# A change to a kernel

A Trainium2 kernel in raw Bass. Each change is traced through the code before it is run; then its result is given, and at the end why.

## The inputs

From the reference program:

~~~python
kernel_name = 'mk_xattn_ffn_d1_seqx_r4_d366f7'
~~~

The reference program's inputs, by name, type and shape:

~~~text
x: float32 [2, 1024, 256]
ctx_1024: float32 [2, 77, 256]
L0_xattn_ln_m_g: float32 [256]
L0_xattn_ln_m_b: float32 [256]
L0_xattn_ln_l_g: float32 [256]
L0_xattn_ln_l_b: float32 [256]
L0_xattn_Wq: float32 [256, 1024]
L0_xattn_Wkv: float32 [256, 2048]
L0_xattn_Wout: float32 [1024, 256]
L0_ffn_group_centroids: float32 [8, 256]
L0_ffn_expert_centroids: float32 [32, 256]
L0_ffn_bias: float32 [32]
L0_ffn_wg: float32 [32, 256, 512]
L0_ffn_wu: float32 [32, 256, 512]
L0_ffn_wd: float32 [32, 512, 256]
L0_ffn_sg: float32 [256, 512]
L0_ffn_su: float32 [256, 512]
L0_ffn_sd: float32 [512, 256]
~~~

## The kernel

This version passes the check below. Parts that the changes do not touch are left out, as marked.

~~~python
from contextlib import ExitStack
import concourse.bass as bass
from concourse import mybir
F32 = mybir.dt.float32
F32R = mybir.dt.float32r
I32 = mybir.dt.int32
U32 = mybir.dt.uint32
ALU = mybir.AluOpType
ACT = mybir.ActivationFunctionType
AX = mybir.AxisListType
P = 128
class Chain:
    def __init__(self, eng, sem):
        self.eng, self.sem, self.n = eng, sem, 0
    def done(self, ins):
        self.n += 1
        ins.then_inc(self.sem, 1)
    def wait(self):
        self.eng.wait_ge(self.sem, self.n)
QUADS = 4
KEY_TILES = 9
TURNS = 8
TURNS_B = TURNS // 2
GROUPS = 4
GT = 4
LAST_D = QUADS - 1
LAST_T = TURNS - 1
FILLS = 5
SCATTERS = GT * 4
WPIECES = 3
HIDS = 4
MAX_STEPS = 6
KEY_PIECES = 3
def turn_slots():
    slots = []
    for d in range(QUADS):
# ... lines 37 to 60 left out
        after = {(0, 1): own_max[1:2],
                 (0, 4): own_max[4:5],
                 (0, 6): own_max[5:],
                 (0, 8): [own("row", d, 1), next_max[0], old("sum", prev)],
                 (1, 1): [],
                 (1, 2): [old("norm", prev), next_max[1]],
# ... lines 67 to 89 left out
        for h in range(2):
            for kt in range(KEY_TILES):
                slots.append([own("st", d, h, kt)] + ([own("add", d, h, kt)] if kt else []) + after.get((h, kt), []))
# ... lines 93 to 132 stand in the diff
              ("lo", "k", 0, 0), ("hi", "q", 0, 0, (0, 1)), ("hi", "q", 0, 0, (2, 3)), ("zc",), ("k", 0, 2),
              ("lo", "q", 0, 0), ("hi", "k", 0, 2, (0, 1)), ("k", 0, 1), ("lo", "k", 0, 2), ("bstat", 0),
              ("hi", "k", 0, 1, (0, 1)), ("bstat", 1), ("lo", "k", 0, 1), ("max", 0, 0, 0), ("v", 0, 0),
              ("max", 0, 0, 1), ("max", 0, 0, 2), ("v", 0, 1), ("max", 0, 0, 3), ("max", 0, 0, 4), ("v", 0, 2),
              ("max", 0, 0, 5), ("neg", 0, 0), ("row", 0, 0)]
    plan = [(ev, 0) for ev in before]
    slots, extra = turn_slots(), extra_events()
    ahead = [ev for slot in slots for ev, back in slot if back == -1]
# ... lines 141 to 168 stand in the diff
              wg, wu, wd, sg, su, sd, out):
    B, S, D = x.shape
    CT = ctx_in.shape[1]
# ... lines 172 to 175 left out
    DT = D // P
    QT_N = S // P
    NT = B * QT_N
    NTOK = B * S
    KEYS = S + CT
    KT_N = QT_N + 1
    G, E = group_c.shape[0], expert_c.shape[0]
    TOPG, TOPK = G // 2, 4
    PER_G = E // G
    HID = wg.shape[2]
    HT = HID // P
    CAP = max(1, int(NTOK / E * TOPK * 1.25))
    CAP_TILES = [(c, min(P, CAP - c)) for c in range(0, CAP, P)]
    CTL = len(CAP_TILES)
    SLOTS = E * CAP
    RW = D + 16
    TOK, GATES, IDS = D, D + 1, D + 1 + TOPK
    EPS = 1e-5
    GE = G + E
    FP = 64
    FJ = CAP // FP
    GTOK = GT * P
    PLAN = whole_plan()
    SCORES = [ev for ev, T in PLAN if ev[0] == "st" and T == 0]
    JOB, HI_N = {}, {}
    jobs = 0
    for ev, T in PLAN:
        if ev[0] in JOB_KINDS:
            JOB[ev, T] = jobs
            jobs += 1
        if ev[0] == "down":
            for i in range(4):
                JOB["y", ev[1], i] = jobs
                jobs += 1
# ... lines 210 to 215 stand in the diff
    NCHUNK = NTOK // 512
    O_T = QUADS
    MAX_T = O_T * 2 * MAX_STEPS
# ... lines 219 to 224 left out
    xslots = nc.dram_tensor("x_slots", [SLOTS + NTOK * TOPK, RW], F32, kind="Internal").ap()
# ... lines 226 to 228 left out
    with ExitStack() as stack:
        def sb(name, shape, dt=F32):
            return stack.enter_context(nc.sbuf_tensor(name, shape, dt))
# ... lines 232 to 238 stand in the diff
        mask4 = sb("mask4", [P, 4, P])
        W = DT * HID
        R_KV = 2 * DT * B * KEYS
# ... lines 242 to 244 left out
        R_VALS = 2 * KT_N * 512
        arena = sb("arena", [P, R_VALS + 2 * KT_N * P + DT * 3 * P + 6 * 512])
        def carver(mem, start=0):
            at = [start]
# ... lines 249 to 276 left out
        ws_hi, ws_lo = ([[arena_r[:, lo:lo + W] for lo in slot] for slot in at] for at in (at_hi, at_lo))
# ... lines 278 to 280 left out
        assert 2 * HT * 512 == 4 * S and 2 * DT * CAP <= 2 * DT * 2 * P + 2 * P
        carve = carver(arena)
        w_raw = [carve(3 * W) for _ in range(2)]
# ... lines 284 to 289 stand in the diff
        def gate_up(pieces, i):
# ... lines 291 to 299 stand in the diff
        def h_tile(t):
            return h_row[t // GT][:, t % GT, 0:D]
        route = sb("route", [P, GT * (GE + 3 * E + G)])
        carve = carver(route)
        sc = carve(GT * GE, "p (t g) -> p t g", t=GT)
        masked, chosen, before = (carve(GT * E, "p (t e) -> p t e", t=GT) for _ in range(3))
        gmask = carve(GT * G, "p (t g) -> p t g", t=GT)
        fill = route[0:FP, 0:2 * RW].rearrange("p (j d) -> p j d", j=2)
        z_two = route[:, 0:2 * D].rearrange("p (t d) -> p t d", t=2)
        ident = sb("ident", [P, P])
        lower = sb("lower", [P, P])
        ones = sb("ones", [P, P])
# ... lines 312 to 318 stand in the diff
        mv = sb("mv", [P, NT + B, 2])
        cstats = sb("cstats", [CT, B, 6])
        std = sb("std", [P, NT + B])
# ... lines 322 to 328 stand in the diff
        top8i = sb("top8i", [P, NT, 8], U32)
        topf = sb("topf", [P, NT, TOPK])
        posk = sb("posk", [P, NT, TOPK])
        keep = sb("keep", [P, NT, TOPK])
        dropslot = sb("dropslot", [P, NT, TOPK])
        slot = sb("slot", [P, NT, TOPK], I32)
# ... lines 335 to 348 left out
        ps_t = [stack.enter_context(nc.psum_tensor(f"ps_t{i}", [P, 512], F32)) for i in range(2)]
# ... lines 350 to 353 left out
        small_in, wout_in, w_in = (sem(n) for n in ("small_in", "wout_in", "w_in"))
        init_out, xslots_out, final_out = (sem(n) for n in ("init_out", "xslots_out", "final_out"))
        fill_ready = sem("fill_ready")
        ew_in, down_in = ([sem(f"{name}{i}") for i in range(2)] for name in ("ew_in", "down_in"))
# ... lines 358 to 367 left out
        job_free = [sem(f"job_free{i}") for i in range(2)]
        var_ready, std_ready, z_ready, zt_ready = (sem(n) for n in ("var_ready", "std_ready", "z_ready", "zt_ready"))
# ... lines 370 to 375 left out
        o_ready, o_free, o_normed = (sem(n) for n in ("o_ready", "o_free", "o_normed"))
        h_ready, h_hi, chosen_ready, gate_in, gate_exp, slots_ready = (
            sem(n) for n in ("h_ready", "h_hi", "chosen_ready", "gate_in", "gate_exp", "slots_ready"))
        w_hi_done, w_lo_done, xe_hi_done = (sem(n) for n in ("w_hi_done", "w_lo_done", "xe_hi_done"))
# ... lines 380 to 388 left out
        def bank_free(eng, j, more=0):
            eng.wait_ge(job_free[j % 2], j // 2 + 1 + more)
        def job_done(eng, j, more=0):
            eng.wait_ge(job_free[j % 2], j // 2 + 2 + more)
        def job_filled(eng, j, more=0):
            eng.wait_ge(job_ready[j % 2], j // 2 + 1 + more)
        def pair_of(T, pp):
            return 2 * (T % TURNS_B) + pp
        block = stack.enter_context(nc.Block())
        @block.sync
        def _(sp):
# ... lines 400 to 406 stand in the diff
            sp.dma_start(cen[0:G, :], group_c).then_inc(small_in, 16)
            sp.dma_start(cen[G:GE, :], expert_c).then_inc(small_in, 16)
            sp.dma_start(bias_bc[:, :], e_bias.partition_broadcast(P)).then_inc(small_in, 16)
            def load_pair(hp):
                for i, (w, col) in enumerate(((Wq, 0), (Wkv, 0), (Wkv, INNER))):
                    sp.dma_start(w_hp[:, :, i, :],
                                 w[:, hp * P + col:(hp + 1) * P + col].rearrange("(k p) n -> p k n", p=P))\
                      .then_inc(w_in, 16)
# ... lines 415 to 421 stand in the diff
                                 w).then_inc(ew_in[slot], 16)
            def load_down(slot, w):
                sp.dma_start(down_of(w_raw[slot][:, 2 * W:3 * W]), w).then_inc(down_in[slot], 16)
            def of_expert(w, e):
                return w[bass.ds(e, 1)].rearrange("o (k p) n -> p (o k) n", p=P)
            for n, (ev, T) in enumerate(PLAN):
                if ev[0] == "k" and ev[2] == 1 and (T or ev[1]):
                    pp = ev[1]
                    sp.wait_ge(pair_hi, max(HI_N[("k", pp, i), T] for i in range(3)))
# ... lines 431 to 436 left out
                    load_pair(pair_of(nxt // 2, nxt % 2))
                if ev[0] == "fill":
# ... lines 439 to 452 stand in the diff
                    load_down(1, of_expert(wd, 0))
                if ev[0] == "accout":
# ... lines 455 to 457 left out
                    sp.dma_start(acc[c * 512:(c + 1) * 512, :].rearrange("(t p) d -> p t d", p=P),
                                 x_sb[:, c * 4:c * 4 + 4, :]).then_inc(acc_in, 16)
            sp.wait_ge(xslots_out, 16 * NT * TOPK)
# ... lines 461 to 489 left out
        def _(pool):
# ... lines 491 to 528 left out
            for ev, T in PLAN:
# ... lines 530 to 541 left out
                if kind == "add":
                    _, d, h, kt = ev
                    rows = P if kt < QT_N else CT
                    pool.wait_ge(exp_done, exp_of(T, d, h, kt))
                    total = rowsum[0:rows, d % 2, h, :]
                    if kt > 1:
                        pool.wait_ge(added, add_of(T, d, h, kt - 1))
                    pool.tensor_tensor(total, probsT[0:rows, h, 0, :] if kt == 1 else total, probsT[0:rows, h, kt, :],
                                       ALU.add).then_inc(added, 1)
                if kind == "norm":
# ... lines 552 to 561 stand in the diff
                        pool.wait_ge(slots_ready, g + 1)
                        if g == 0:
                            pool.wait_ge(init_out, 32 * FJ)
                    t, k = i // TOPK, i % TOPK
                    pool.indirect_dma_start(
                        out=xslots[:, :],
                        out_offset=bass.IndirectOffsetOnAxis(ap=slot[:, g * GT + t, k:k + 1].bitcast(U32), axis=0),
                        in_=h_row[g][:, t, :], in_offset=None).then_inc(xslots_out, 16)
            pool.wait_ge(acc_in, 16 * NCHUNK)
            def add(par, turn):
# ... lines 572 to 586 left out
        def _(pe):
# ... lines 588 to 602 left out
            def up(slot, width, ht, x_hi, x_lo, g0):
# ... lines 604 to 632 left out
            for ev, T in PLAN:
# ... lines 634 to 768 left out
                if kind == "pos":
                    pe.wait_ge(chosen_ready, a + 1)
                    pos = bank[:, 0:GT * E]
                    pe.matmul(pos, lower[:, :], chosen.rearrange("p t e -> p (t e)"), start=True, stop=False)
                    pe.matmul(pos, ones[:, :], before.rearrange("p t e -> p (t e)"), start=False, stop=True)\
                      .then_inc(job_ready[jn % 2], 1)
                if kind == "up":
# ... lines 776 to 782 stand in the diff
                    y = [JOB["y", a, i] for i in range(4)]
                    pe.wait_ge(w_lo_done, WPIECES)
                    down(0, [(i * P, P) for i in range(4)], [ps_t[jn % 2][:, 0:D] for jn in y], a * HT,
                         lambda i: bank_free(pe, y[i]), [job_ready[jn % 2] for jn in y])
            for jn in range(J_EXPERT - PADS, J_EXPERT):
                bank_free(pe, jn)
                pe.sem_inc(job_ready[jn % 2], 1)
# ... lines 790 to 821 left out
            last = E // 2 - 1
# ... lines 823 to 828 left out
        def _(dve):
# ... lines 830 to 837 left out
            def spread(src, sts, lo, n, rows=P):
                for t in range(n):
                    seq.done(dve.bn_stats(sts[0:rows, t, :], src[0:rows, t, :]))
                seq.wait()
                for t in range(n):
                    seq.done(dve.bn_aggr(mv[0:rows, lo + t, :], sts[0:rows, t, :]))
                seq.wait()
                dve.sem_inc(var_ready, 1)
# ... lines 846 to 877 left out
            def low_hid(n):
                dve.wait_ge(hid_hi_done, n + 1)
                ht = n % HT
                dve.tensor_tensor(hid_lo[:, ht, :], hid32[ht][:, :], hid_hi[:, ht, :].bitcast(F32), ALU.subtract)\
                   .then_inc(hid_done, 1)
            def top4(g, src, width):
                for i in range(GT):
                    seq.done(dve.max(top8[:, g * GT + i, :], src[:, i, 0:width]))
                seq.wait()
                for i in range(GT):
                    t = g * GT + i
                    seq.done(dve.max_index(top8i[:, t, :], top8[:, t, :], src[:, i, 0:width]))
                seq.wait()
                seq.done(dve.tensor_copy(topf[:, group(g), :], top8i[:, group(g), 0:TOPK]))
                seq.wait()
            def group(g):
                return slice(g * GT, (g + 1) * GT)
            def hot(g, dst, width):
                seq.done(dve.tensor_tensor(dst, topf[:, group(g), :].unsqueeze(3).broadcast_to([P, GT, TOPK, width]),
# ... lines 897 to 909 stand in the diff
                seq.wait()
                seq.done(dve.tensor_scalar(gmask, gmask, -1.0, 1e9, ALU.add, ALU.mult))
                seq.wait()
# ... lines 913 to 926 stand in the diff
                    seq.done(dve.memset(before[:, 0, :], 0.0))
                seq.wait()
# ... lines 929 to 931 left out
                dve.sem_inc(chosen_ready, 1)
                if g < GROUPS - 1:
                    seq.done(dve.tensor_tensor(carries[:, :], before[:, GT - 1, :], chosen[:, GT - 1, :], ALU.add))
            def gates(g):
# ... lines 936 to 941 left out
                seq.done(dve.tensor_scalar(h_row[g][:, :, TOK], dropslot[:, h, 0], -float(SLOTS), 1.0 / TOPK,
                                           ALU.add, ALU.mult))
                seq.wait()
                seq.done(dve.tensor_tensor(gate[:, h, :], posk[:, h, :],
# ... lines 946 to 964 stand in the diff
                seq.done(dve.tensor_copy(h_row[g][:, :, GATES:GATES + TOPK], gate[:, h, :]))
                seq.wait()
                seq.done(dve.tensor_tensor(slot[:, h, :], posk[:, h, :], dropslot[:, h, :], ALU.add))
                seq.wait()
                dve.sem_inc(slots_ready, 1)
# ... lines 970 to 983 left out
            roots_in = 6
            for ev, T in PLAN:
                kind, a = ev[0], ev[1] if len(ev) > 1 else None
                if (ev, T) in JOB:
                    jn = JOB[ev, T]
                    bank, free = ps_t[jn % 2], job_free[jn % 2]
# ... lines 990 to 1011 left out
                if kind == "cenn":
# ... lines 1013 to 1019 left out
                    dve.sem_inc(cen_ready, 1)
                if kind == "zs":
                    if a == 0:
                        dve.wait_ge(init_out, 32 * FJ)
# ... lines 1024 to 1031 stand in the diff
                                                gb[:, 1, k:k + 1], ALU.mult, ALU.add)
                        if k == DT - 1:
                            ins.then_inc(free, 1)
# ... lines 1035 to 1043 left out
                if kind == "lo":
                    _, which, pp, i = ev
                    jn = JOB[ev[1:], T]
                    bank, free = ps_t[jn % 2], job_free[jn % 2]
# ... lines 1048 to 1069 left out
                if kind == "row":
# ... lines 1071 to 1074 left out
                    dve.tensor_tensor(q2[h][r, c:c + 512], bank[r, :],
                                      mask4[r, :, :].rearrange("p a n -> p (a n)"), ALU.mult).then_inc(free, 1)
                if kind == "sum":
                    job_filled(dve, jn)
                    dve.reciprocal(rinv[:, :], bank[:, :]).then_inc(free, 1)
                if kind == "cen":
                    job_filled(dve, jn)
                    dve.tensor_copy(cT[:, a, :], bank[:, 0:GE]).then_inc(free, 1)
                if kind == "out":
                    t = T // TURNS_B * QT_N + a % 2 * GT + ev[2] * 2
                    job_filled(dve, jn)
                    dve.tensor_tensor(x_sb[:, t:t + 2, :], x_sb[:, t:t + 2, :],
# ... lines 1087 to 1107 stand in the diff
                    seq.wait()
                if kind == "low":
                    _, g, k = ev
                    jn = JOB[("turned", g, k), T]
                    c = slice(g * GTOK, (g + 1) * GTOK)
# ... lines 1113 to 1147 stand in the diff
                        job_filled(dve, jn)
                        t = a * GT + i
                        dve.tensor_tensor(x_sb[:, t, :], ps_t[jn % 2][:, 0:D], x_sb[:, t, :], ALU.add)\
                           .then_inc(job_free[jn % 2], 1)
                if kind == "ws1":
                    weights_lo_1 = slice(a * W, (a + 1) * W)
                    dve.wait_ge(w_hi_done, WPIECES + a + 1)
                    dve.tensor_tensor(ws_lo[1][a], w_raw[1][:, weights_lo_1], ws_hi[1][a].bitcast(F32),
                                      ALU.subtract).then_inc(w_lo_done, 1)
# ... lines 1157 to 1163 left out
            def hidden(g0, width, between=None):
                split = width // P * P
                def low(ht):
                    dve.wait_ge(hid_hi_done, g0 + ht + 1)
                    dve.tensor_tensor(hid_lo[:, ht, 0:split], hid32[ht][:, 0:split],
                                      hid_hi[:, ht, 0:split].bitcast(F32), ALU.subtract).then_inc(hid_done, 1)
                for ht in range(HT):
                    dve.wait_ge(hid_done, g0 + ht + 1)
                    dve.wait_ge(silu_done, g0 + ht + 1)
                    dve.tensor_tensor(hid32[ht][:, 0:width], silu[ht % 2][:, 0:width],
                                      ps_st[:, ht % 2, 0:width], ALU.mult).then_inc(gu_free, 1)
                    if ht:
                        low(ht - 1)
                    if between:
                        between(ht)
                low(HT - 1)
# ... lines 1180 to 1213 left out
        def _(act):
# ... lines 1215 to 1232 left out
            def high_hid(n):
                act.wait_ge(gu_free, n + 2 + 1)
                act.activation(hid_hi[:, n % HT, :], hid32[n % HT][:, :], ACT.Copy).then_inc(hid_hi_done, 1)
            act.wait_ge(pair_consts, 1)
            for ev, T in PLAN:
                kind, a = ev[0], ev[1] if len(ev) > 1 else None
                if (ev, T) in JOB:
                    jn = JOB[ev, T]
                    bank, free = ps_t[jn % 2], job_free[jn % 2]
# ... lines 1242 to 1252 left out
                if kind == "zl":
                    c = slice(KEYS + a * 256, KEYS + (a + 1) * 256)
                    job_done(act, JOB[("zt", a), T])
                    act.activation(kvT_hi[:, :, c], kvT[:, :, c], ACT.Copy).then_inc(kv_hi, 1)
                if kind == "root":
                    g = a
                    act.wait_ge(var_ready, stats_in + g + 1)
                    h = slice(g * GT, (g + 1) * GT)
                    act.activation(std[:, h], mv[:, h, 1], ACT.Sqrt, bias=eps[:, :]).then_inc(std_ready, 1)
                    act.activation(rnorm[:, h], mv[:, h, 1], ACT.Sqrt, scale=float(D)).then_inc(std_ready, 1)
                    if g == 1:
                        act.preload_act_table(ACT.Exp)
                if kind == "turned":
                    c = slice(a * GTOK, (a + 1) * GTOK)
                    job_filled(act, jn)
                    act.activation(hT[a][:, ev[2], :], bank[:, :], ACT.Copy)
                    act.activation(hT_hi[:, ev[2], c], bank[:, :], ACT.Copy).then_inc(h_hi, 1)
                if kind == "gexp":
                    h = slice(a * GT, (a + 1) * GT)
                    act.wait_ge(gate_in, a + 1)
                    act.activation(posk[:, h, :], keep[:, h, :], ACT.Exp).then_inc(gate_exp, 1)
                if kind == "w":
                    act.wait_ge(w_in, (2 * T + a) * 48 + 48)
                    act.activation(w_hi[:, :, :, :], w_hp[:, :, 0:2, :], ACT.Copy).then_inc(w_hi_ready, 1)
# ... lines 1277 to 1297 left out
                if kind == "av" and ev[2] == KT_N - 1:
                    act.wait_ge(o_ready, T * O_T + a + 1)
                    act.activation(oT[:, :], ps_o[:, :], ACT.Copy).then_inc(o_free, 1)
                if kind == "out" and ev[2] == 1:
                    job_filled(act, jn)
                if kind == "st":
                    _, d, h, kt = ev
                    n = SCORES.index(ev)
                    rows = P if kt < QT_N else CT
                    if T or d:
                        act.wait_ge(added, add_of(T, d - 1, h, max(kt, 1)))
# ... lines 1309 to 1327 stand in the diff
                    if a == 2:
                        act.wait_ge(down_in[1], 16)
                    act.activation(ws_hi[1][a], w_raw[1][:, a * W:(a + 1) * W], ACT.Copy).then_inc(w_hi_done, 1)
            def weights_hi(slot, piece):
                act.activation(ws_hi[slot][piece], w_raw[slot][:, piece * W:(piece + 1) * W], ACT.Copy)\
                   .then_inc(w_hi_done, 1)
            def activate(g0, width, between=None):
                split = width // P * P
                def high(ht):
# ... lines 1337 to 1398 left out
~~~

## The check

Each version is built for the chip and then run in the instruction-level simulator with its race detector on. The run must end, and the outputs must be finite and agree with the reference within bounds. A version can fail by a data race, a semaphore race, a deadlock, NaN or inf, wrong values, a read of memory that it has not written, or a refusal by the build. The simulator fills memory that was never written with NaN and refuses most reads of bytes that still belong to an earlier tile. The race detector takes semaphore waits and drains, with what follows from them, as order. Queue order serves between TensorE's matmuls and transposes, except in the row-tile case below; on another engine it does not order a compute instruction's write after an earlier compute instruction's read, whatever the distance. It also counts as data races, when nothing orders them, two engines on one PSUM bank and 32-partition quadrant, reads included; two matmuls from different row tiles of one tiling mode into one bank and quadrant; and two Pool instructions in which different Q7 cores both read or both write the same 16 partitions, the cores being counted from each operand's start partition. A wait on an engine's compute instruction covers its earlier compute instructions. Most reads of SBUF or PSUM bytes last written under another tensor's name are refused, padding included.

## Change 1, to the kernel above

~~~diff
--- before.py
+++ after.py
@@ -93,40 +93,86 @@
     return slots
 def extra_events():
     extra = {}
-    def put(T, d, h, kt, *events):
-        extra.setdefault((T, d, h, kt), []).extend(events)
-    for j, (T, d) in enumerate(((0, 1), (0, 2), (0, 3), (1, 0), (1, 1))):
-        put(T, d, 0, 6, ("fill", j))
-    put(0, 0, 0, 4, ("cenn",))
-    for i, (T, d) in enumerate(((1, 2), (2, 0), (2, 2), (3, 0))):
-        put(T, d, 0, 7, ("zs", i))
-        put(T, d, 1, 7, ("zt", i))
-        put(T, d, 1, 8, ("zl", i))
-    put(4, 0, 0, 6, ("stat", 0))
-    put(4, 1, 0, 1, ("stat", 1))
-    put(4, 1, 0, 6, ("root", 0), ("root", 1))
-    for g, (T, d) in enumerate(((4, 2), (6, 2))):
-        put(T, d - 1, 1, 7, ("normed", g))
-        put(T, d, 0, 1, ("turned", g, 0))
-        put(T, d, 0, 2, ("low", g, 0))
-        put(T, d, 0, 5, ("turned", g, 1))
-        put(T, d, 0, 6, ("low", g, 1))
-        put(T, d, 0, 7, ("score", g))
-        put(T, d, 1, 0, ("top", g))
-        put(T, d, 1, 1, ("mask", g))
-        put(T, d, 1, 5, ("best", g))
-        put(T, d, 1, 8, ("hot", g))
-        put(T, d + 1, 0, 1, ("gexp", g))
-        put(T, d + 1, 0, 6, ("gates", g))
-        put(T + 1, 0, 0, 4, ("pos", g))
-        put(T + 1, 0, 0, 7, ("places", g))
+    def put(block, h, kt, place, *events):
+        extra.setdefault((block // QUADS, block % QUADS, h, kt), []).extend((place, ev) for ev in events)
+    def a(block, *events):
+        put(block, 1, 3, "mid", *events)
+    def b(block, *events):
+        put(block, 1, 6, "row", *events)
+    def c(block, *events):
+        put(block, 0, 5, "end", *events)
+    def d(block, *events):
+        put(block, 1, 8, "end", *events)
+    def ring(block, *events):
+        put(block, 1, 0, "end", *events)
+    def ring_early(block, *events):
+        put(block, 0, 2, "end", *events)
+    for j in range(FILLS):
+        put(1 + j, 0, 6, "end", ("fill", j))
+    a(0, ("cenn",))
+    for i in range(4):
+        a(6 + 2 * i, ("zs", i))
+        ring(7 + 2 * i, ("zt", i))
+        a(7 + 2 * i, ("ze", i))
+        d(7 + 2 * i, ("zl", i))
+    a(16, ("stat_a", 0))
+    b(16, ("stat_b", 0))
+    a(17, ("stat_a", 1))
+    b(17, ("stat_b", 1))
+    put(17, 1, 7, "end", ("root", 0), ("root", 1))
+    a(18, ("norm_a", 0))
+    b(18, ("norm_b", 0))
+    d(18, ("norm_c", 0))
+    ring(19, ("turned", 0, 0))
+    a(19, ("low", 0, 0))
+    b(19, ("norm_a", 1))
+    d(19, ("norm_b", 1))
+    ring_early(20, ("turned", 0, 1))
+    c(20, ("low", 0, 1))
+    ring(20, ("score", 0))
+    a(20, ("scored", 0), ("top", 0))
+    b(20, ("mask_a", 0))
+    d(20, ("mask_b", 0))
+    a(21, ("best_a", 0))
+    b(21, ("best_b", 0))
+    d(21, ("norm_c", 1))
+    put(22, 0, 4, "end", ("gexp", 0))
+    c(22, ("hot_a", 0))
+    a(22, ("hot_b", 0))
+    b(22, ("hot_c", 0))
+    d(22, ("gates", 0))
+    ring(23, ("pos", 0))
+    a(23, ("places_a", 0))
+    b(23, ("places_b", 0))
+    ring_early(24, ("turned", 1, 0))
+    c(24, ("low", 1, 0))
+    ring(24, ("turned", 1, 1))
+    a(24, ("low", 1, 1))
+    ring(25, ("score", 1))
+    a(25, ("scored", 1), ("top", 1))
+    b(25, ("mask_a", 1))
+    d(25, ("mask_b", 1))
+    c(26, ("best_a", 1))
+    a(26, ("best_b", 1), ("hot_a", 1))
+    b(26, ("hot_b", 1))
+    d(26, ("hot_c", 1))
+    put(26, 1, 4, "end", ("gexp", 1))
+    ring(27, ("pos", 1))
+    a(27, ("places_a", 1))
+    b(27, ("gates", 1))
+    d(27, ("places_b", 1))
     spots = [(0, 2), (0, 7), (1, 2), (1, 7)]
     for i in range(SCATTERS):
-        put(5, 1 + i // 4, *spots[i % 4], ("scat", 0, i)) if i < 12 else put(6, 0, *spots[i % 4], ("scat", 0, i))
-        put(7, 0, 1, (1, 3, 5, 8)[i], ("scat", 1, i)) if i < 4 else put(7, i // 4, *spots[i % 4], ("scat", 1, i))
-    put(LAST_T, LAST_D, 1, 6, ("wload",))
-    put(LAST_T, LAST_D, 1, 7, ("stat", 2))
-    put(LAST_T, LAST_D, 1, 8, ("root", 2), ("ws", 0), ("ws", 1))
+        put(24 + i // 4, *spots[i % 4], "end", ("scat", 0, i))
+        put(28 + i // 4, *spots[i % 4], "end", ("scat", 1, i))
+    put(30, 0, 6, "end", ("wload", 0))
+    put(30, 1, 7, "end", ("ws", 0))
+    c(31, ("wl", 0))
+    put(31, 0, 6, "end", ("wload", 1))
+    put(31, 1, 5, "end", ("ws", 1))
+    put(31, 1, 6, "end", ("wl", 1), ("wload", 2))
+    put(31, 1, 7, "end", ("stat_a", 2), ("stat_b", 2))
+    put(31, 1, 8, "end", ("root", 2))
     return extra
 def whole_plan():
     before = [("w", 0), ("kv", 0), ("zn",), ("k", 0, 0), ("hi", "k", 0, 0, (0, 1)), ("q", 0, 0), ("kv", 1),
@@ -141,28 +187,40 @@
     assert set(ahead) <= set(before), set(ahead) - set(before)
     for T in range(TURNS):
         for slot in slots:
-            for ev, back in slot:
+            more = extra.get((T,) + slot[0][0][1:], [])
+            for n, (ev, back) in enumerate(slot):
+                place = "row" if ev[0] == "row" else "mid" if n == len(slot) - 1 else None
+                plan += [(new, T) for at, new in more if at == place]
                 if 0 <= T - back < TURNS:
                     plan.append((ev, T - back))
                 elif T == 0 and ev[0] == "out":
                     plan.append((("cen", ev[2]), 0))
-            plan += [(ev, T) for ev in extra.get((T,) + slot[0][0][1:], [])]
+            plan += [(new, T) for at, new in more if at == "end"]
     end = [ev for slot in slots for ev, back in slot if back == 1]
     assert [ev[0] for ev in end] == ["av"] * 3 + ["sum", "norm", "out", "out"]
     scats = [[("scat", g, i) for i in range(SCATTERS)] for g in range(GROUPS)]
-    def ups(c, *hts):
-        return [("up", c, ht) for ht in hts]
-    tail = end[:3] + [("normed", 2), end[3], ("turned", 2, 0), ("turned", 2, 1), ("low", 2, 0), ("low", 2, 1),
-                      end[4], ("ws", 2), ("score", 2), end[5], end[6], ("stat", 3), ("root", 3)]
-    tail += ups(0, 0, 1) + [("top", 2), ("mask", 2), ("normed", 3), ("turned", 3, 0), ("turned", 3, 1),
-                            ("low", 3, 0), ("low", 3, 1), ("best", 2), ("hot", 2), ("gexp", 2)]
-    tail += ups(0, 2, 3) + [("score", 3), ("pos", 2), ("gates", 2), ("places", 2)] + scats[2]
-    tail += [("low_hid", 0), ("down", 0), ("top", 3), ("mask", 3), ("best", 3), ("hot", 3), ("gexp", 3), ("accout", 0)]
-    tail += ups(1, 0, 1) + [("pos", 3), ("gates", 3), ("places", 3)] + scats[3] + ups(1, 2, 3)
-    tail += [("low_hid", 1), ("down", 1), ("accout", 1)]
-    tail += ups(2, 0, 1, 2, 3) + [("low_hid", 2), ("down", 2), ("accout", 2)]
-    tail += ups(3, 0) + [("ws1", 0)] + ups(3, 1) + [("ws1", 1)] + ups(3, 2) + [("ws1", 2)] + ups(3, 3)
-    tail += [("low_hid", 3), ("down", 3), ("accout", 3)]
+    av, total, norm, outs = end[:3], end[3], end[4], end[5:]
+    def hidden(c, ht):
+        return [("up", c, ht), ("silu", c, ht)] + ([("high", c, ht - 1)] if ht else []) + \
+               [("hid", c, ht)] + ([("lowh", c, ht - 1)] if ht else [])
+    def last(c):
+        return [("high", c, HIDS - 1), ("lowh", c, HIDS - 1), ("down", c), ("accout", c)]
+    tail = av + [("up", 0, 0), ("norm_a", 2), ("norm_b", 2), total, ("silu", 0, 0), ("up", 0, 1), ("turned", 2, 0),
+                 ("turned", 2, 1), ("hid", 0, 0), norm, ("silu", 0, 1), ("low", 2, 0), ("low", 2, 1), ("hid", 0, 1),
+                 ("ws", 2), ("wl", 2), ("norm_c", 2), ("up", 0, 2), ("score", 2), ("scored", 2)] + outs
+    tail += [("silu", 0, 2), ("high", 0, 0), ("lowh", 0, 0), ("hid", 0, 2), ("stat_a", 3), ("stat_b", 3), ("root", 3),
+             ("high", 0, 1), ("lowh", 0, 1), ("top", 2), ("up", 0, 3), ("mask_a", 2), ("mask_b", 2), ("silu", 0, 3),
+             ("hid", 0, 3), ("high", 0, 2), ("lowh", 0, 2), ("norm_a", 3), ("norm_b", 3), ("best_a", 2), ("best_b", 2),
+             ("turned", 3, 0), ("turned", 3, 1), ("high", 0, 3), ("lowh", 0, 3), ("hot_a", 2), ("hot_b", 2),
+             ("hot_c", 2), ("gexp", 2), ("low", 3, 0), ("low", 3, 1), ("norm_c", 3), ("pos", 2), ("score", 3),
+             ("gates", 2), ("places_a", 2), ("places_b", 2), ("scored", 3)] + scats[2]
+    tail += [("down", 0), ("accout", 0)] + hidden(1, 0) + [("top", 3), ("mask_a", 3), ("mask_b", 3)] + hidden(1, 1)
+    tail += [("best_a", 3), ("best_b", 3), ("gexp", 3), ("hot_a", 3)] + hidden(1, 2) + [("hot_b", 3), ("hot_c", 3)]
+    tail += hidden(1, 3) + [("pos", 3), ("gates", 3), ("places_a", 3), ("places_b", 3)] + scats[3] + last(1)
+    tail += hidden(2, 0) + hidden(2, 1) + hidden(2, 2) + hidden(2, 3) + last(2)
+    for ht in range(HIDS):
+        tail += hidden(3, ht) + ([("ws1", ht)] if ht < WPIECES else [])
+    tail += last(3)
     return plan + [(ev, LAST_T) for ev in tail]
 JOB_KINDS = ("k", "q", "v", "row", "sum", "out", "cen", "zt", "turned", "score", "pos")
 def xattn_moe(nc, x, ctx_in, ln_m_g, ln_m_b, ln_l_g, ln_l_b, Wq, Wkv, Wout, group_c, expert_c, e_bias,
@@ -210,6 +268,7 @@
         if ev[0] == "hi" and ev[4][-1] == (1 if ev[1] == "k" else 3):
             HI_N[ev[1:4], T] = len(HI_N) + 1
     PADS = jobs % 2
+    TURNED_IN = [T for ev, T in PLAN if ev[0] == "turned" and ev[2] == DT - 1]
     J_EXPERT = jobs + PADS
     assert DT == 2 and KT_N == KEY_TILES and TOPG == TOPK and B == 2 and TURNS == HP and HT == HIDS
     assert FJ == FILLS and FJ * FP == CAP and NT == GROUPS * GT
@@ -232,7 +291,8 @@
         def sem(name):
             return stack.enter_context(nc.semaphore(name))
         x_sb = sb("x_sb", [P, NT, D])
-        ctx_sb = sb("ctx_sb", [CT, B, D])
+        spare = sb("spare", [P, 2 * 512])
+        ctx_sb = spare[0:CT, 0:B * D].rearrange("p (t d) -> p t d", t=B)
         kvT = sb("kvT", [P, DT, B * KEYS])
         wout_sb = sb("wout_sb", [P, HP, D])
         ident4 = sb("ident4", [P, 4, P], F32R)
@@ -284,6 +344,7 @@
         xg, y_sb = ([carve(CTL * n, "p (c n) -> p c n", c=CTL) for _ in range(2)] for n in (RW, D))
         silu = [carve(512) for _ in range(2)]
         assert 6 * W + 2 * CTL * (RW + D) + 2 * 512 <= R_VALS + KT_N * P
+        shared_raw = [arena[:, R_VALS:R_VALS + W]]
         at_hid = [R_VALS + 2 * KT_N * P, R_VALS + KT_N * P, R_VALS + KT_N * P + 512, R_SUM]
         hid32 = [arena[:, lo:lo + 512] for lo in at_hid]
         hT_hi, hT_lo = kvT_hi[:, :, 0:NTOK], kvT_lo[:, :, 0:NTOK]
@@ -291,9 +352,10 @@
             return pieces[i].rearrange("p (k n) -> p k n", k=DT)
         def down_of(piece):
             return piece.rearrange("p (k n) -> p k n", k=HT)
-        at_group = [0, 0, KEYS, 0]
-        h_row = [kvT[:, 0, lo:lo + GT * RW].rearrange("p (t d) -> p t d", t=GT) for lo in at_group]
-        hT = [kvT[:, 1, lo:lo + DT * GTOK].rearrange("p (k n) -> p k n", k=DT) for lo in at_group]
+        h_row = [kvT[:, g % 2, g // 2 * KEYS:g // 2 * KEYS + GT * RW].rearrange("p (t d) -> p t d", t=GT)
+                 for g in range(GROUPS)]
+        hT = [(kvT[:, 0, 0:DT * GTOK] if g == GROUPS - 1 else spare[:, 0:DT * GTOK])
+              .rearrange("p (k n) -> p k n", k=DT) for g in range(GROUPS)]
         onehot, picked = ([hT[g][:, i, :].rearrange("p (t k e) -> p t k e", t=GT, k=TOPK) for g in range(GROUPS)]
                           for i in range(2))
         assert GT * RW <= KEYS and DT * GTOK <= KEYS and GTOK == GT * TOPK * E
@@ -312,7 +374,7 @@
         gb = sb("gb", [P, 4, DT])
         eps = sb("eps", [P, 1])
         bias_bc = sb("bias_bc", [P, E])
-        cen = sb("cen", [GE, D])
+        cen = spare[0:GE, B * D:B * D + D]
         cstat = sb("cstat", [GE, 4])
         cT = sb("cT", [P, DT, GE])
         stats = sb("stats", [P, QT_N, 6])
@@ -322,7 +384,8 @@
         rstd = sb("rstd", [P, NT + B])
         ssq = sb("ssq", [P, NT])
         rnorm = sb("rnorm", [P, NT])
-        sq_junk = sb("sq_junk", [GE, D])
+        sq_junk = spare[0:GE, B * D + D:B * D + 2 * D]
+        pos_of = sb("pos_of", [P, GT, TOPK])
         piece_max = sb("piece_max", [P, 4, KEY_PIECES])
         carries = sb("carries", [P, E])
         top8 = sb("top8", [P, NT, 8])
@@ -400,7 +463,7 @@
             for i in range(2):
                 sp.dma_start(x_sb[:, i * GT:(i + 1) * GT, :],
                              x[0, i * GTOK:(i + 1) * GTOK].rearrange("(t p) d -> p t d", p=P)).then_inc(x_in[i], 16)
-            sp.dma_start(ctx_sb[:, :, :], ctx_in.rearrange("b t d -> t b d")).then_inc(small_in, 16)
+            sp.dma_start(ctx_sb, ctx_in.rearrange("b t d -> t b d")).then_inc(small_in, 16)
             for i, v in enumerate((ln_l_g, ln_l_b, ln_m_g, ln_m_b)):
                 sp.dma_start(gb[:, i, :], v.rearrange("(k p) -> p k", p=P), allow_slow_non_contiguous=True)\
                   .then_inc(small_in, 16)
@@ -415,7 +478,7 @@
             load_pair(0)
             sp.dma_start(x_sb[:, QT_N:NT, :], x[1].rearrange("(t p) d -> p t d", p=P)).then_inc(x_in[2], 16)
             sp.dma_start(wout_sb[:, :, :], Wout.rearrange("(h p) n -> p h n", p=P)).then_inc(wout_in, 16)
-            spare = xslots[0:SLOTS, :].rearrange("(e j p) d -> j p e d", e=E, p=FP)
+            spare_rows = xslots[0:SLOTS, :].rearrange("(e j p) d -> j p e d", e=E, p=FP)
             def load_weights(slot, *parts):
                 for i, w in enumerate(parts):
                     sp.dma_start(w_raw[slot][:, i * W:(i + 1) * W].rearrange("p (k n) -> p k n", n=w.shape[-1]),
@@ -439,14 +502,19 @@
                     j = ev[1]
                     sp.wait_ge(fill_ready, j + 1)
                     sp.dma_start(acc[NTOK + j * FP:NTOK + (j + 1) * FP, :], fill[:, j % 2, 0:D]).then_inc(init_out, 16)
-                    sp.dma_start(spare[j], fill[:, j % 2, :].unsqueeze(1).broadcast_to([FP, E, RW]))\
+                    sp.dma_start(spare_rows[j], fill[:, j % 2, :].unsqueeze(1).broadcast_to([FP, E, RW]))\
                         .then_inc(init_out, 16)
-                if ev[0] == "wload":
+                if ev == ("wload", 0):
+                    sp.wait_ge(o_ready, LAST_T * O_T + 2)
+                    sp.dma_start(gate_up(shared_raw, 0), sg.rearrange("(k p) n -> p k n", p=P)).then_inc(ew_in[0], 16)
+                if ev == ("wload", 1):
+                    sp.wait_ge(w_lo_done, 1)
+                    sp.dma_start(gate_up(shared_raw, 0), su.rearrange("(k p) n -> p k n", p=P)).then_inc(ew_in[0], 16)
+                if ev == ("wload", 2):
                     job_filled(sp, JOB[("out", LAST_D - 1, 1), LAST_T])
                     sp.wait_ge(added, add_of(LAST_T, LAST_D, 0, 5))
-                    load_weights(0, *(w.rearrange("(k p) n -> p k n", p=P) for w in (sg, su)))
                     load_down(0, sd.rearrange("(k p) n -> p k n", p=P))
-                if ev[0] == "sum" and n > PLAN.index((("wload",), LAST_T)):
+                if ev[0] == "sum" and n > PLAN.index((("wload", 2), LAST_T)):
                     job_filled(sp, JOB[ev, T])
                     sp.wait_ge(added, add_of(LAST_T, LAST_D, 1, KT_N - 1))
                     load_weights(1, *(of_expert(w, 0) for w in (wg, wu)))
@@ -552,10 +620,10 @@
                     job_done(pool, JOB[("sum", ev[1]), T])
                     pool.wait_ge(o_free, T * O_T + ev[1] + 2)
                     pool.tensor_tensor(oT[:, :], oT[:, :], rinv[:, :], ALU.mult).then_inc(o_normed, 1)
-                if kind == "ws":
-                    pool.wait_ge(w_hi_done, ev[1] + 1)
-                    pool.tensor_tensor(ws_lo[0][ev[1]], w_raw[0][:, ev[1] * W:(ev[1] + 1) * W],
-                                       ws_hi[0][ev[1]].bitcast(F32), ALU.subtract).then_inc(w_lo_done, 1)
+                if kind == "wl" and ev[1] == 2:
+                    pool.wait_ge(w_hi_done, 3)
+                    pool.tensor_tensor(ws_lo[0][2], w_raw[0][:, 2 * W:3 * W], ws_hi[0][2].bitcast(F32),
+                                       ALU.subtract).then_inc(w_lo_done, 1)
                 if kind == "scat":
                     _, g, i = ev
                     if i == 0:
@@ -776,7 +844,7 @@
                     if a == 0:
                         pe.wait_ge(w_lo_done, 2)
                     if ev[2] == 0:
-                        job_done(pe, JOB[("turned", a, DT - 1), 4 + 2 * a if a < 2 else LAST_T])
+                        job_done(pe, JOB[("turned", a, DT - 1), TURNED_IN[a]])
                     up(0, 512, ev[2], lambda k: hT_hi[:, k, a * 512:(a + 1) * 512],
                        lambda k: hT_lo[:, k, a * 512:(a + 1) * 512], a * HT)
                 if kind == "down":
@@ -897,13 +965,14 @@
                                            iota_e[:, 0:width].unsqueeze(1).unsqueeze(1)
                                            .broadcast_to([P, GT, TOPK, width]), ALU.is_equal))
                 seq.wait()
-            def mask_groups(g):
+            def mask_groups_a(g):
                 gh = picked[g][:, :, :, 0:G]
                 hot(g, gh, G)
                 seq.done(dve.tensor_reduce(gmask, gh.rearrange("p t k g -> p t g k"), AX.X, ALU.add))
                 seq.done(dve.tensor_tensor(sc[:, :, G:GE], sc[:, :, G:GE],
                                            bias_bc[:, :].unsqueeze(1).broadcast_to([P, GT, E]), ALU.add))
                 seq.wait()
+            def mask_groups_b(g):
                 m4 = masked.rearrange("p t (g i) -> p t g i", i=PER_G)
                 seq.done(dve.tensor_tensor(m4, sc[:, :, G:GE].rearrange("p t (g i) -> p t g i", i=PER_G),
                                            gmask.unsqueeze(3).broadcast_to([P, GT, G, PER_G]), ALU.mult))
@@ -913,14 +982,11 @@
                 seq.done(dve.tensor_tensor(m4, m4, gmask.unsqueeze(3).broadcast_to([P, GT, G, PER_G]), ALU.add))
                 seq.wait()
             def best_experts(g):
-                top4(g, masked, E)
                 seq.done(dve.tensor_tensor(keep[:, group(g), :], top8[:, group(g), 0:TOPK],
                                            top8[:, group(g), 0:1].broadcast_to([P, GT, TOPK]), ALU.subtract))
                 seq.wait()
                 dve.sem_inc(gate_in, 1)
             def count_experts(g):
-                hot(g, onehot[g], E)
-                seq.done(dve.tensor_reduce(chosen, onehot[g].rearrange("p t k e -> p t e k"), AX.X, ALU.add))
                 if g:
                     seq.done(dve.tensor_copy(before[:, 0, :], carries[:, :]))
                 else:
@@ -946,19 +1012,21 @@
                                            gsum[:, h].unsqueeze(2).broadcast_to([P, GT, TOPK]), ALU.mult))
                 seq.done(dve.tensor_scalar(topf[:, h, :], topf[:, h, :], float(CAP), None, ALU.mult))
                 seq.wait()
-            def places(g, jn):
+            def places_a(g, jn):
                 h = group(g)
                 job_filled(dve, jn)
                 pos = ps_t[jn % 2][:, 0:GT * E].rearrange("p (t e) -> p t e", t=GT)
                 dve.tensor_tensor(picked[g], onehot[g], pos.unsqueeze(2).broadcast_to([P, GT, TOPK, E]), ALU.mult)\
                    .then_inc(job_free[jn % 2], 1)
                 job_done(dve, jn)
-                seq.done(dve.tensor_reduce(posk[:, h, :], picked[g], AX.X, ALU.add))
-                seq.wait()
-                seq.done(dve.tensor_scalar(keep[:, h, :], posk[:, h, :], float(CAP), None, ALU.is_lt))
+                seq.done(dve.tensor_reduce(pos_of[:, :, :], picked[g], AX.X, ALU.add))
+                seq.wait()
+            def places_b(g):
+                h = group(g)
+                seq.done(dve.tensor_scalar(keep[:, h, :], pos_of[:, :, :], float(CAP), None, ALU.is_lt))
                 seq.done(dve.tensor_tensor(topf[:, h, :], topf[:, h, :], dropslot[:, h, :], ALU.subtract))
                 seq.wait()
-                seq.done(dve.tensor_tensor(posk[:, h, :], posk[:, h, :], topf[:, h, :], ALU.add))
+                seq.done(dve.tensor_tensor(posk[:, h, :], pos_of[:, :, :], topf[:, h, :], ALU.add))
                 seq.done(dve.tensor_tensor(gate[:, h, :], gate[:, h, :], keep[:, h, :], ALU.mult))
                 seq.wait()
                 seq.done(dve.tensor_tensor(posk[:, h, :], posk[:, h, :], keep[:, h, :], ALU.mult))
@@ -1024,8 +1092,10 @@
                     t = QT_N + a * 2
                     scaled(z_two, x_sb[:, t:t + 2, :], t, 2)
                     dve.sem_inc(zs_ready, 1)
-                if kind == "zt":
+                if kind == "ze":
                     c = slice(KEYS + a * 256, KEYS + (a + 1) * 256)
+                    jn = JOB[("zt", a), T]
+                    bank, free = ps_t[jn % 2], job_free[jn % 2]
                     job_filled(dve, jn)
                     for k in range(DT):
                         ins = dve.tensor_scalar(kvT[:, k, c], bank[:, k * 256:(k + 1) * 256], gb[:, 0, k:k + 1],
@@ -1087,21 +1157,31 @@
                                       bank[:, :].rearrange("p (t n) -> p t n", t=2), ALU.add).then_inc(free, 1)
                     if T % TURNS_B == TURNS_B - 1 and a >= 2:
                         job_done(dve, jn)
-                if kind == "stat":
-                    spread(x_sb[:, group(a), :], stats, a * GT, GT)
-                if kind == "normed":
+                if kind == "stat_a":
+                    for t in range(GT):
+                        seq.done(dve.bn_stats(stats[:, t, :], x_sb[:, a * GT + t, :]))
+                    seq.wait()
+                if kind == "stat_b":
+                    for t in range(GT):
+                        seq.done(dve.bn_aggr(mv[:, a * GT + t, :], stats[:, t, :]))
+                    seq.wait()
+                    dve.sem_inc(var_ready, 1)
+                if kind in ("norm_a", "norm_b"):
                     h = group(a)
-                    dve.wait_ge(std_ready, roots_in + 2 + 2 * (a + 1))
-                    if a in (1, 3):
-                        dve.wait_ge(xslots_out, 16 * SCATTERS * (1 if a == 1 else 2))
-                    seq.done(dve.reciprocal(rstd[:, h], std[:, h]))
-                    seq.wait()
-                    for t in range(a * GT, (a + 1) * GT):
+                    if kind == "norm_a":
+                        dve.wait_ge(std_ready, roots_in + 2 + 2 * (a + 1))
+                        seq.done(dve.reciprocal(rstd[:, h], std[:, h]))
+                        seq.wait()
+                    for t in range(a * GT, a * GT + 2) if kind == "norm_a" else range(a * GT + 2, (a + 1) * GT):
                         seq.done(dve.tensor_scalar(h_tile(t), x_sb[:, t, :], mv[:, t, 0:1], rstd[:, t:t + 1],
                                                    ALU.subtract, ALU.mult))
+                    if kind == "norm_b":
+                        seq.wait()
+                        dve.sem_inc(h_ready, 1)
+                if kind == "norm_c":
+                    h = group(a)
                     seq.done(dve.tensor_tensor(rnorm[:, h], rnorm[:, h], rstd[:, h], ALU.mult))
                     seq.wait()
-                    dve.sem_inc(h_ready, 1)
                     seq.done(dve.tensor_scalar(rnorm[:, h], rnorm[:, h], 1e-12, None, ALU.max))
                     seq.wait()
                     seq.done(dve.reciprocal(ssq[:, h], rnorm[:, h]))
@@ -1113,35 +1193,49 @@
                     dve.wait_ge(h_hi, g * DT + k + 1)
                     dve.tensor_tensor(hT_lo[:, k, c], ps_t[jn % 2][:, :], hT_hi[:, k, c].bitcast(F32), ALU.subtract)\
                        .then_inc(job_free[jn % 2], 1)
-                if kind == "score":
+                if kind == "scored":
+                    jn = JOB[("score", a), T]
                     job_filled(dve, jn)
-                    dve.tensor_tensor(sc, bank[:, 0:GT * GE].rearrange("p (t g) -> p t g", t=GT),
+                    dve.tensor_tensor(sc, ps_t[jn % 2][:, 0:GT * GE].rearrange("p (t g) -> p t g", t=GT),
                                       ssq[:, group(a)].unsqueeze(2).broadcast_to([P, GT, GE]), ALU.mult)\
-                       .then_inc(free, 1)
+                       .then_inc(job_free[jn % 2], 1)
                 if kind == "top":
                     job_done(dve, JOB[("score", a), T])
                     top4(a, sc, G)
-                if kind == "mask":
-                    mask_groups(a)
-                if kind == "best":
+                if kind == "mask_a":
+                    mask_groups_a(a)
+                if kind == "mask_b":
+                    mask_groups_b(a)
+                if kind == "best_a":
+                    top4(a, masked, E)
+                if kind == "best_b":
                     best_experts(a)
-                if kind == "hot":
+                if kind == "hot_a":
+                    hot(a, onehot[a], E)
+                if kind == "hot_b":
+                    seq.done(dve.tensor_reduce(chosen, onehot[a].rearrange("p t k e -> p t e k"), AX.X, ALU.add))
+                    seq.wait()
+                if kind == "hot_c":
                     count_experts(a)
                 if kind == "gates":
                     gates(a)
-                if kind == "places":
-                    places(a, JOB[("pos", a), T])
-                if kind == "up":
+                if kind == "places_a":
+                    places_a(a, JOB[("pos", a), T])
+                if kind == "places_b":
+                    places_b(a)
+                if kind == "hid":
                     n = a * HT + ev[2]
                     ht = ev[2]
                     dve.wait_ge(hid_done, n + 1)
                     dve.wait_ge(silu_done, n + 1)
                     dve.tensor_tensor(hid32[ht][:, :], silu[ht % 2][:, :], ps_st[:, ht % 2, :], ALU.mult)\
                        .then_inc(gu_free, 1)
-                    if ht:
-                        low_hid(n - 1)
-                if kind == "low_hid":
-                    low_hid(a * HT + HT - 1)
+                if kind == "lowh":
+                    low_hid(a * HT + ev[2])
+                if kind == "wl" and a < 2:
+                    dve.wait_ge(w_hi_done, a + 1)
+                    dve.tensor_tensor(ws_lo[0][a], shared_raw[0], ws_hi[0][a].bitcast(F32), ALU.subtract)\
+                       .then_inc(w_lo_done, 1)
                 if kind == "down":
                     for i in range(4):
                         jn = JOB["y", a, i]
@@ -1309,19 +1403,18 @@
                     act.wait_ge(st_ready, T * ST_T + n + 1)
                     act.activation(probsT[0:rows, h, kt, :], ps_st[0:rows, n % 3, :], ACT.Exp).then_inc(exp_done, 1)
                 if kind == "ws":
-                    if a == 0:
-                        act.wait_ge(ew_in[0], 32)
-                    if a == 2:
+                    if a < 2:
+                        act.wait_ge(ew_in[0], 16 * (a + 1))
+                    else:
                         act.wait_ge(down_in[0], 16)
-                    act.activation(ws_hi[0][a], w_raw[0][:, a * W:(a + 1) * W], ACT.Copy).then_inc(w_hi_done, 1)
-                if kind == "up":
+                    raw = shared_raw[0] if a < 2 else w_raw[0][:, 2 * W:3 * W]
+                    act.activation(ws_hi[0][a], raw, ACT.Copy).then_inc(w_hi_done, 1)
+                if kind == "silu":
                     n, ht = a * HT + ev[2], ev[2]
                     act.wait_ge(gu_ready, n + 1)
                     act.activation(silu[ht % 2][:, :], ps_m[:, ht % 2, :], ACT.Silu).then_inc(silu_done, 1)
-                    if ht:
-                        high_hid(n - 1)
-                if kind == "low_hid":
-                    high_hid(a * HT + HT - 1)
+                if kind == "high":
+                    high_hid(a * HT + ev[2])
                 if kind == "ws1":
                     if a == 0:
                         act.wait_ge(ew_in[1], 32)
~~~

### Trace

1. Hunks in order.
- `extra_events`: events get a block number and a place (row/mid/end); old stages are split into `_a/_b/_c`, and zt/ze, score/scored, ws/wl, up/silu/high/hid/lowh.
- `whole_plan`: inserts by place and rewrites the tail, with `("up", 0, 0)` right after the last `av`.
- `TURNED_IN`: records the turn of each last `turned`.
- `spare` [128,1024]: new tensor, now holding `ctx_sb`, `cen`, `sq_junk`.
- `shared_raw`: arena columns R_VALS to R_VALS+W.
- `h_row` and `hT`: moved within kvT and spare.
- `pos_of`: new small tensor.
- SP: `spare_rows`, and `wload` 0/1/2.
- Pool: only `wl` 2. DVE: `wl` 0 and 1.
- PE: `job_done` index from `TURNED_IN`.
- DVE: masks, best, hot and places are split; `normed` becomes `norm_a/b/c`, and its `xslots_out` wait disappears.
- ACT: ws, silu and high are separated.

2. Sizes. The asserts give QT_N = 8, S = 1024, NT = 16, GT = 4 and GTOK = 512. With DT = 2, D = 256 and RW = 272. GT*RW = 1088 and the assert keeps that within KEYS. FJ*FP = 320 = CAP, CTL = 3. HT = 4 gives HID = 512, W = 1024. R_VALS = 9216.

3. `spare` as three constants. ctx_sb takes columns 0:512, cen 512:768, sq_junk 768:1024. All stay under one tensor name, so nothing is read under a foreign name. Slices such as `cen[0:G, :]` remain legal on an access pattern. hT[0] overwrites them first at `turned 0 0`, block 19; centroid and context work belongs to turn 0, and many bank handshakes lie between. This closes with the `cen` jobs' `.then_inc(free, 1)` in turn 0.

4. `shared_raw` against V and silu. It covers arena columns 9216:10240. `wload 0` at block 30 waits `o_ready >= 7*4+2`, which covers every av of turn 6. Whether turn 7 reads V from the other half is decided by left-out carving. The silu tiles start at 6144+3168 = 9312 and overlap it. Can `silu 0 0` overwrite su before `wl 1` reads it? `wl 1` raises `w_lo_done` to 2, PE `up` waits `pe.wait_ge(w_lo_done, 2)`, and silu waits `gu_ready`: ordered.

5. Weight semaphores. wload 0 makes ew_in[0] 16; ws 0 waits 16; wl 0 waits w_hi_done 1 and makes w_lo_done 1; wload 1 waits 1 before overwriting; ew_in[0] goes to 32; ws 1 waits 32. Could Pool's `wl 2` supply the 2 that PE awaits? It needs w_hi_done 3. ACT issues ws 2 after `silu 0 0`, which needs PE's `up 0 0`, which already passed the wait. No semaphore race. The plan order for SP (block 30, block 31 h0 kt6, block 31 h1 kt6) has `wl 0` at h0 kt5 ahead of wload 1, so no cycle here.

6. Hidden pieces in the tail. Before hid 1 there are zero lowh events, before hid 2 one, before hid 3 two, and before hid 4 four. The old loop gave the same counts at each point (`if ht: low_hid(n - 1)`). `high 0 0` follows `hid 0 0`, and `lowh 0 0` follows `high 0 0`. The waits on hid_done and gu_free are met as before.

7. Banks held longer. In the tail `pos 2`, `score 3`, `places_a 2`, `scored 3` leave two jobs outstanding, one per bank, and DVE frees them in that order. `turned 3 0/1` is followed by `low 3 0/1` with no job between. For zt at (1,0) and ze at (1,3), the slot lines that stand between are partly left out, so that stretch stays unverified.

8. Turn keys. turned 0 is in blocks 19 and 20, so its low events carry T 4 and 5 and match their own blocks. `TURNED_IN` = [5, 6, 7, 7]. `pos 0` and `places_a 0` share T 5; `pos 1` and `places_a 1` share T 6.

9. `pos_of` and gates. `gates(1)` now runs between `places_a 1` and `places_b 1` and needs the exponentials in posk. `places_a` writes `pos_of` instead, and `places_b` reads it after that call's `seq.wait()`. The values survive.

10. hT 0, 1 and 2 share spare. `turned 1 0` at block 24 overwrites onehot[0]. The last onehot read is the multiply in `places_a 0`, block 23, which increments job_free. `picked[0]` is overwritten at block 24 (1,0), after DVE has freed the later row job of block 23. A wait on that increment covers the earlier reduce.

11. h_row placement, which decides whether removing the DVE wait is sound.
- h_row[0] = kvT[:, 0, 0:1088]
- h_row[1] = kvT[:, 1, 0:1088]
- h_row[2] = kvT[:, 0, KEYS:KEYS+1088]
- h_row[3] = kvT[:, 1, KEYS:KEYS+1088]

The four rows are disjoint, so `norm_a 1` and `norm_a 3` no longer overwrite a scatter's source. For h_row against h_row, dropping `dve.wait_ge(xslots_out, ...)` is sound.

12. hT[3], though, is `kvT[:, 0, 0:DT * GTOK]` = kvT[:, 0, 0:1024]. That lies inside h_row[0]. Who still reads h_row[0]? The sixteen scatters `("scat", 0, i)`, blocks 24 to 27, with `in_=h_row[g][:, t, :]`. For i = 0 that is columns 0:272 of the span; for i = 15, t = 3, columns 816:1088. Each signals completion only on `xslots_out`.

13. Who writes hT[3]? ACT, at `turned 3 0` in the tail: `act.activation(hT[a][:, ev[2], :], bank[:, :], ACT.Copy)`, columns 0:512, then 512:1024. Its printed wait is `job_filled(act, jn)`, meaning PE's transposes are done. PE's input comes from DVE's `norm_b 3`, after `h_ready`. `norm_a 3` waits only `std_ready`. The old wait for 16*SCATTERS*2 stood exactly there and is gone.

14. Can another route order it? Pool issues the scatters with waits on `slots_ready` and, once, `init_out`; it waits on no scatter completion there. Issuing a DMA is not its completion: the Trainium skill's DMA page leaves the full completion semaphore as the ordering an author has. The printed wait on xslots_out is SP's `sp.wait_ge(xslots_out, 16 * NT * TOPK)`, after the plan. It needs the group 3 scatters too, which come after `turned 3`, so it cannot protect this write. DVE's later hot 3 and places_a 3 writes into the same bytes have no wait on it either.

15. Weighing. The group 0 DMA reads and ACT's write of kvT[:, 0, 0:1024] have no printed ordering path. Elapsed time may keep the values right, yet the detector counts only ordering. Left-out code could hold another wait, and the zt/ze stretch could hide a cycle, but neither is shown. The forecast is a data race on kvT between a group 0 scatter and the group 3 hT copy.

Verdict before the run: it fails with a data race (chance of passing: 9 in 100).

### Result

The version failed with a data race.

~~~text
RaceCondition: Single-core race (core 0)
WRITE(kvT) without proper synchronization with prior op READ(kvT) that updates xslots_out to 64, but this WRITE only waited on xslots_out >= 0. The prior op is SDMA packets on SWDGE queue 0 (qPoolDynamic) engines 0,1,2,3,4,5,6,7,8,9,10,11,12,13,14,15 (#5 on engine 0).
Prior Instruction I-1631 :  PL DMACopy out=[dt.float32@x_slots_set:[[272, 18432], [1, 272]]] in=[dt.float32@kvT_set:[[4404, 128], [1, 272]], dt.uint32@slot_set+3:[[64, 128], [1, 1]], R[Pool_last_index_1629]] queue=qPoolDynamic mode=Copy oob_is_err=True cce_op=AluOpType.bypass single_packet=False ant_dge_precooked=False  update:S[xslots_out]+=16
Current Instruction I-13610 : ACT Activation wait:S[job_ready1]>=153 out=[dt.float32@kvT_set:[[4404, 128], [1, 512]]] in=[dt.float32@ps_t1_set:[[512, 128], [1, 512]], 0, 1, 0] func=ActivationFunctionType.Copy 
~~~

## Trying a fix

Steps 12 to 14 found it: I-1631 is a group 0 scatter reading `h_row[0]` (its count 64), I-13610 ACT's `hT[3]` copy, waiting only on `job_ready1`. The dropped group 3 wait for 512 must return at `norm_a`, before `slots_ready` admits group 2's uncounted scatters.

~~~diff
--- before.py
+++ after.py
@@ -1171,4 +1171,6 @@
                     if kind == "norm_a":
                         dve.wait_ge(std_ready, roots_in + 2 + 2 * (a + 1))
+                        if a == GROUPS - 1:
+                            dve.wait_ge(xslots_out, 2 * 16 * SCATTERS)
                         seq.done(dve.reciprocal(rstd[:, h], std[:, h]))
                         seq.wait()
~~~

The wait for 512 covers all 32 scatters of groups 0 and 1, and reaches ACT through `h_ready` and the transposes. Group 2's scatters follow `places_b 2`, later on DVE, so they cannot race the count. Pool issues the counted scatters before the tail, so no cycle shows. `norm_a 1` needs no wait, its row being separate. The main risk is a later fault in the reordered tail or left-out expert code that the first race hid. Chance of passing: 86 in 100.

The patched version passed the check.

The pass confirms that ordering the scatters of groups 0 and 1 before ACT's copy removes the race; nothing was run on a chip. The patch cures the fault but holds `norm_a 3`, and DVE work behind it, earlier than the copy needs. "must return at `norm_a`" is too strong: ACT's first `turned 3` would also serve, since `places_b 2` follows `low 3`. The path through `h_ready` rests on PE's left-out wait.

## Why change 1 failed

The deciding rule, from the Trainium skill's DMA page: issuing a DMA does not order a compute engine's later write after its read; waiting for its full completion count does. In the passing kernel `hT[3]` lay in `kvT[:, 1, 0:1024]`, away from every `h_row`, and `normed 3` waited for both groups' scatters as well. On a chip a late scatter could send transposed data into `x_slots`. The hazard is real, though the long gap should make it rare.

The trace in hindsight. The forecast was right. Steps 12 to 14 decided it and hold, and the message confirms the writer, the reader and the missing wait. Step 4's bound is looser than the code: `o_ready` 30 reaches turn 7, quad 1. Steps 3, 4, 7 and 10 rested partly on left-out slot, carving or read lines. The patched version passes and keeps those arrangements, so it settles their doubts for the check, including the possible zt/ze cycle in step 7; it settles nothing about the chip.

To carry over. When a buffer is relocated and a wait is dropped because its old overlap is gone, compare the new address range of every view with the sources of DMAs still in flight, and find for each overlap a wait on their full completion count, or another wait or drain from which their completion follows.
